# Two-layer gated cross-attention with two mixture-of-experts feed-forwards

A Trainium2 kernel in raw Bass, and a series of changes to it. Each change is traced through the code, then its result is given.

The kernel keeps the tokens in `xs` and runs `attention(0)`, a feed-forward over `E0` = 8 experts, `attention(1)`, and then a shared and a top-two routed feed-forward over `E1` = 7 experts. Each engine runs its own program, and only semaphores with running counts order one engine against another. The sync queue streams weight pieces into the slots of `raw`. For each piece the scalar engine writes the high part into `w_hi` (`hi13`, `hi2`), and gpsimd or the vector engine then subtracts it from `raw` to give `w_lo` (`lo13`, `lo2`, `lo2_first`). The tensor engine multiplies with both parts into PSUM banks, which the scalar and vector engines read back.

## The inputs

The reference program's inputs, by name, type and shape:

~~~text
x: float32 [8, 256, 256]
ctx_1024: float32 [8, 77, 256]
g_xattn: float32 [2]
g_ffn: float32 [2]
L0_xattn_Wq: float32 [256, 256]
L0_xattn_Wkv: float32 [512, 256]
L0_xattn_Wout: float32 [256, 256]
L0_xattn_bout: float32 [256]
L0_ffn_w1: float32 [8, 256, 704]
L0_ffn_w3: float32 [8, 256, 704]
L0_ffn_w2: float32 [8, 704, 256]
L1_xattn_W_q: float32 [256, 256]
L1_xattn_b_q: float32 [256]
L1_xattn_W_k: float32 [256, 256]
L1_xattn_b_k: float32 [256]
L1_xattn_W_v: float32 [256, 256]
L1_xattn_b_v: float32 [256]
L1_xattn_W_o: float32 [256, 256]
L1_xattn_b_o: float32 [256]
L1_ffn_ln_g: float32 [256]
L1_ffn_ln_b: float32 [256]
L1_ffn_Wr: float32 [256, 7]
L1_ffn_W1: float32 [7, 256, 1024]
L1_ffn_W3: float32 [7, 256, 1024]
L1_ffn_W2: float32 [7, 1024, 256]
L1_ffn_W1s: float32 [256, 1024]
L1_ffn_W3s: float32 [256, 1024]
L1_ffn_W2s: float32 [1024, 256]
~~~

## The kernel

This version passes the check below. Parts that the changes do not touch are left out, as marked.

~~~python
from contextlib import ExitStack
import numpy as np
import concourse.bass as bass
from concourse import mybir
ALU = mybir.AluOpType
ACT = mybir.ActivationFunctionType
F32 = mybir.dt.float32
F32R = mybir.dt.float32r
I32 = mybir.dt.int32
AX_X = mybir.AxisListType.X
P = 128
B, S, D = 8, 256, 256
KT = D // P
HALVES = S // P
T = B * HALVES
KV, H, HD = 77, 16, 16
HT = H // KT
SW = HT // 2 * KV
PT = -(-HT * KV // P)
PR = -(-HT * KV // PT)
E0, F0 = 8, 704
C0 = S // E0
M0 = 6
E1, F1, CAP = 7, 1024, 732
FT = F1 // P
SLOTS = E1 * CAP
TT, TR = 6, CAP // 6
HC = CAP // 2
EPS = 1e-5
PIECE = 512
Q, K, V, O = range(4)
def flamingo_program(nc, x, ctx_t, attn_w, rows, cols, gates, router_w, w_first, w_second, xe, ye, out):
    with ExitStack() as scope:
        def sem(name):
            return scope.enter_context(nc.semaphore(name))
        def psum(name, shape):
            return scope.enter_context(nc.psum_tensor(name, shape, F32))
        place = [nc.sbuf_base + (-nc.sbuf_base) % 64]
        def sb(name, shape, dt=F32):
            size = int(np.prod(shape[1:])) * 4
            t = nc.alloc_sbuf_tensor_at(name, shape, dt, offset=place[0])
            place[0] += size + (-size) % 64
            return t
# ... lines 44 to 112 left out
        best = sb("best", [P, T])
        e_dif = sb("e_dif", [P, T])
        den = sb("den", [P, T])
        gates12 = sb("gates12", [P, 2, T])
# ... lines 117 to 155 left out
        s_psum, max_done, sub_done, exp_done, sum_done, recip_done, norm_done = (
            sem(n) for n in ("s_psum", "max_done", "sub_done", "exp_done", "sum_done", "recip_done", "norm_done"))
        pt_psum, pt_ready, v_psum, v_ready, pv_psum, ot_ready, o_psum, x_new = (
            sem(n) for n in ("pt_psum", "pt_ready", "v_psum", "v_ready", "pv_psum", "ot_ready", "o_psum", "x_new"))
        x_ffn, xb_done = sem("x_ffn"), sem("xb_done")
        hi13, lo13, hi2, lo2, lo2_first = sem("hi13"), sem("lo13"), sem("hi2"), sem("lo2"), sem("lo2_first")
        gu_psum, silu_done, gu_free, hid_hi_done, hid_ready, tail_zero = (
            sem(n) for n in ("gu_psum", "silu_done", "gu_free", "hid_hi_done", "hid_ready", "tail_zero"))
# ... lines 164 to 166 left out
        yr_psum, yr_copied, y_stored = sem("yr_psum"), sem("yr_copied"), sem("y_stored")
        route, e_done, pos_psum, slots_ready = sem("route"), sem("e_done"), sem("pos_psum"), sem("slots_ready")
        scattered, rows_kept = sem("scattered"), sem("rows_kept")
        gathered = [sem(f"gathered{i}") for i in range(4)]
        added, final, stored = sem("added"), sem("final"), sem("stored")
        PIECES0 = M0 * E0
        SHARED_CHUNKS = B * S // PIECE
        EARLY = SHARED_CHUNKS // 2
        GU_SHARED = M0 * E0
        GU_ROUTED = GU_SHARED + FT * EARLY
        GU_LATE = GU_ROUTED + 2 * FT * E1
        STREAM = E1 + 2
# ... lines 179 to 188 left out
        RUNS = place_values_pieces()
        ZERO_PIECES = -(-SLOTS * D // P // (B * HALVES * D))
        def mm3(o, a_hi, a_lo, b_hi, b_lo, start, stop):
            nc.tensor.matmul(o, a_hi, b_hi, start=start, stop=False)
            nc.tensor.matmul(o, a_hi, b_lo, start=False, stop=False)
            return nc.tensor.matmul(o, a_lo, b_hi, start=False, stop=stop)
        def piece13_slot_load(x1, f):
            return E0 + (2 * x1 if f < 4 else x1) + 1
        def piece2_slot_load(x1, j):
            return E0 + 2 * x1 + 2
        def settle(eng):
            eng.wait_ge(consts, 1)
        block = scope.enter_context(nc.Block())
        @block.sync
        def _(sp):
            def load_wa(layer):
                for kt in range(KT):
                    sp.dma_start(wa[:, kt], attn_w[layer, kt]).then_inc(wa_in, 16)
                for kt in range(KT):
                    sp.dma_start(ctx_all[:, kt, :], ctx_t[kt].rearrange("p b n -> p (b n)")).then_inc(ctx_all_in, 16)
            def place_values(b, g):
                sp.wait_ge(v_ready, g + 1)
                for dt in range(KT):
                    if not isinstance(g, int) or g > 0:
                        sp.wait_ge(pv_psum, KT * g - KT + 1 + dt)
                    for tile, p, h, r, n in RUNS:
                        at = (dt * HT + h) * HD
                        sp.dma_start(v_blk[p:p + n, dt * PT + tile, h * HD:(h + 1) * HD],
                                     v_rows[r:r + n, bass.ds(b % 2, 1), at:at + HD].rearrange("p a d -> p (a d)")).then_inc(v_in[dt], 16)
            def load_ctx(b):
                sp.dma_start(ctx_b[:], ctx_t[:, :, b, :].rearrange("k p n -> p k n")).then_inc(ctx_in, 16)
            def attention_loads(layer):
                load_ctx(0)
                sp.wait_ge(v_zero, layer + 1)
                sp.wait_ge(v_psum, B * layer + 1)
                load_ctx(1)
                place_values(0, B * layer)
                with sp.Fori(1, B - 1) as b:
                    sp.wait_ge(v_psum, b + B * layer + 1)
                    load_ctx(b + 1)
                    place_values(b, b + B * layer)
                place_values(B - 1, B * layer + B - 1)
            sp.dma_start(gate[:], gates).then_inc(small_in, 16)
            sp.dma_start(row[:], rows).then_inc(small_in, 16)
            sp.dma_start(bias_cols[:], cols).then_inc(small_in, 16)
            sp.dma_start(rw[:], router_w).then_inc(small_in, 16)
            sp.dma_start(xs[:, 0:HALVES, :], x[:, 0:HALVES, :]).then_inc(x_first, 16)
            load_wa(0)
            sp.dma_start(xs[:, HALVES:, :], x[:, HALVES:, :]).then_inc(x_rest, 16)
            for m in range(M0 + 3):
                sp.dma_start(raw[:, m, :], w_first[0, m]).then_inc(raw_in[m], 16)
            sp.wait_ge(zeros, 1)
            flat = xe.rearrange("s d -> (s d)").rearrange("(p n) -> p n", p=P)
            wide, at = B * HALVES * D, 0
            while at < SLOTS * D // P:
                n = min(wide, SLOTS * D // P - at)
                sp.dma_start(flat[:, at:at + n], yh_rows[:, 0:n]).then_inc(zero_out, 16)
                at += n
            attention_loads(0)
            def gate_up_load(e, m):
                sp.wait_ge(lo13, M0 * (e - 1) + m + 1)
                sp.dma_start(raw[:, m, :], w_first[e, m]).then_inc(raw_in[m], 16)
            def down_load(e, j):
                if j == 0:
                    sp.wait_ge(lo2, e)
                else:
                    sp.wait_ge(lo2_first, 2 * (e - 1) + j)
                sp.dma_start(raw[:, M0 + j, :], w_first[e, M0 + j]).then_inc(raw_in[M0 + j], 16)
            for m in range(M0):
                gate_up_load(1, m)
            with sp.Fori(0, E0 - 2) as e:
                for m in range(M0):
                    if m < 3:
                        down_load(e + 1, m)
                    gate_up_load(e + 2, m)
            for j in range(3):
                down_load(E0 - 1, j)
            for m in range(M0):
                sp.wait_ge(lo13, M0 * (E0 - 1) + m + 1)
                sp.dma_start(raw[:, m, :], w_second[0, m]).then_inc(raw_in[m], 16)
            sp.wait_ge(x_new, B)
            load_wa(1)
            sp.wait_ge(lo2, E0)
            sp.wait_ge(lo2_first, 2 * E0)
            for f in range(M0, FT):
                sp.dma_start(raw[:, f, :], w_second[0, f]).then_inc(raw_in[f], 16)
            attention_loads(1)
            def weights(x1):
                return x1 % (STREAM - 1) if isinstance(x1, int) else x1
            def pieces2(x1):
                for j in range(4):
                    sp.wait_ge(lo13, PIECES0 + FT * x1 + j + 1)
                    sp.dma_start(raw[:, j, :], w_second[weights(x1), FT + j]).then_inc(raw_in[j], 16)
            def pieces13(x1):
                for f in range(FT):
                    if f < 4:
                        sp.wait_ge(lo2, E0 + 4 * (x1 - 1) + f + 1)
                    else:
                        sp.wait_ge(lo13, PIECES0 + FT * (x1 - 1) + f + 1)
                    sp.dma_start(raw[:, f, :], w_second[weights(x1), f]).then_inc(raw_in[f], 16)
            def load_slots(e):
                rows_e = xe[bass.ds(e * CAP, CAP), :] if not isinstance(e, int) else xe[e * CAP:(e + 1) * CAP, :]
                sp.dma_start(xe_in, rows_e.rearrange("(j p) d -> p j d", p=TR)).then_inc(xe_load, 16)
            def store_outputs(e):
                sp.wait_ge(yr_copied, TT * e + TT)
                rows_e = ye[bass.ds(e * CAP, CAP), :] if not isinstance(e, int) else ye[e * CAP:(e + 1) * CAP, :]
                sp.dma_start(rows_e.rearrange("(j p) d -> p j d", p=TR), y_out).then_inc(y_stored, 16)
            pieces2(0)
            pieces13(1)
            sp.wait_ge(scattered, 16 * 2 * T)
            load_slots(0)
            def expert_loads(e, last):
                if not last:
                    sp.wait_ge(xet_psum, 4 * e + 4)
                    load_slots(e + 1)
                pieces2(e + 1)
                pieces13(e + 2)
                store_outputs(e)
            with sp.Fori(0, E1 - 1) as e:
                expert_loads(e, False)
            expert_loads(E1 - 1, True)
            pieces2(STREAM - 1)
            for c in range(4):
                sp.wait_ge(final, 4 * c + 4)
                sp.dma_start(out[:, 4 * c:4 * c + 4, :], xs[:, 4 * c:4 * c + 4, :]).then_inc(stored, 16)
            sp.wait_ge(stored, 64)
        @block.tensor
        def _(pe):
            def transpose4(o, src):
                for kt in range(KT):
                    for h in range(HALVES):
                        last = nc.tensor.transpose(o[:, kt * S + h * P:kt * S + (h + 1) * P],
# ... lines 321 to 334 left out
            def norm_t(g):
                pe.wait_ge(xn_ready, g + 1)
                transpose4(bank[0], xn).then_inc(xnt_psum, 1)
            def norm2_t(g):
                pe.wait_ge(xn2_ready, g + 1)
                transpose4(bank[0], xn2).then_inc(xn2t_psum, 1)
# ... lines 341 to 347 left out
            def scores(g, b, u, first):
                dt, qt = divmod(u, 2)
                if not (first and u < 2):
                    pe.wait_ge(sub_done, 4 * g + u - 1)
                for hf in range(2):
# ... lines 353 to 355 left out
            def prob_transposes(g, u):
                pe.wait_ge(norm_done, 4 * g + u + 1)
                if not (isinstance(g, int) and g == 0 and u == 0):
                    pe.wait_ge(pt_ready, 8 * g + 2 * u)
                for grp, tiles in enumerate(((0, 1, 2), (3, 4))):
# ... lines 361 to 363 left out
            def weighted_values(g, dt):
                pe.wait_ge(pt_ready, 8 * g + 4 * dt + 4)
                pe.wait_ge(v_in[dt], 16 * len(RUNS) * (g + 1))
                for j in range(PT):
                    last = nc.tensor.matmul(bank[1][:, dt * S:(dt + 1) * S], v_blk[0:PR, dt * PT + j, :],
                                            prob_t[0:PR, dt * PT + j, :], start=j == 0, stop=j == PT - 1)
                last.then_inc(pv_psum, 1)
            def project_out(g):
                pe.wait_ge(ot_ready, g + 1)
# ... lines 373 to 384 left out
            def values(g):
                pe.wait_ge(ctx_in, 16 * (g + 1))
                for kt in range(KT):
                    last = nc.tensor.matmul(bank[0][0:KV, 0:D], ctx_b[:, kt, :], wa[:, kt, V, :], start=kt == 0, stop=kt == KT - 1)
                last.then_inc(v_psum, 1)
            def attention_step(layer, b, n):
                g = b + B * layer
                start = layer == 0 and n == 0
                settled = n is None or n >= 2
                pe.wait_ge(qt_ready, g + 1)
                pe.wait_ge(kb_ready, g + 1)
                scores(g, b, 0, start)
                if n != 0:
                    weighted_values(g - 1, 0)
                    prob_transposes(g - 1, 2)
                scores(g, b, 1, start)
                if n != 0:
                    prob_transposes(g - 1, 3)
                if settled:
                    pe.wait_ge(v_ready, g + 1)
                    norm2_t(g - 2)
                scores(g, b, 2, start)
                if n != 0:
                    weighted_values(g - 1, 1)
                prob_transposes(g, 0)
                if layer == 1 and settled:
                    route_logits(g - 2, b - 2)
                scores(g, b, 3, start)
                if n != B - 1:
                    if not settled:
                        pe.wait_ge(v_ready, g + 1)
                    else:
                        pe.wait_ge(stage_ready, g - 1)
                        if layer == 1:
                            pe.wait_ge(logit_done, b - 1)
                    norm_t(g + 1)
                if n != 0:
                    project_out(g - 1)
                prob_transposes(g, 1)
                if n != B - 1:
                    if n != 0:
                        pe.wait_ge(x_new, g)
                    queries(g + 1)
                    values(g + 1)
# ... lines 429 to 457 left out
            def first_layer(e):
                for m in range(M0):
                    pe.wait_ge(hi13, M0 * e + m + 1)
                    pe.wait_ge(lo13, M0 * e + m + 1)
                    pe.wait_ge(gu_free, M0 * e + m + 1)
# ... lines 463 to 470 left out
                for k in range(M0):
                    j, c = k // 2, k % 2 * D
                    pe.wait_ge(hid_ready, M0 * e + k + 1)
                    if k % 2 == 0:
                        pe.wait_ge(hi2, 3 * e + j + 1)
                        if j == 0:
                            pe.wait_ge(lo2, e + 1)
# ... lines 478 to 498 left out
            def shared_base(c):
                return GU_SHARED + FT * c if c < EARLY else GU_LATE + FT * (c - EARLY)
            def shared_gate_up(c, f):
                n = shared_base(c) + f
                pe.wait_ge(gu_free, n + 2)
                gate_up(n, f, PIECE, *([a[:, kt, c * PIECE:(c + 1) * PIECE] for kt in range(KT)] for a in (act_hi, act_lo)))
            def shared_down(c, j):
                if 4 * c + j >= 2:
                    pe.wait_ge(ys_done, 4 * c + j - 1)
                down(bank_p[j % 2][:, 0:D], j * P, P, shared_base(c) if j == 0 else None).then_inc(ys_psum, 1)
            def shared_weights(entry):
                pe.wait_ge(hi13, PIECES0 + FT * (entry + 1))
                pe.wait_ge(lo13, PIECES0 + FT * (entry + 1))
            def shared_down_weights(entry):
                pe.wait_ge(hi2, 3 * E0 + 4 * (entry + 1))
                pe.wait_ge(lo2, E0 + 4 * (entry + 1))
            def shared(c):
                for f in range(FT):
                    shared_gate_up(c, f)
                shared_down_weights(0 if c < EARLY else STREAM - 1)
                for j in range(4):
                    shared_down(c, j)
# ... lines 521 to 532 left out
            def expert(e, last_one):
                pe.wait_ge(xe_ready, 4 * e + 4)
                for hf in range(2):
                    for f in range(FT):
                        n = GU_ROUTED + 2 * FT * e + FT * hf + f
                        if hf == 0:
                            pe.wait_ge(hi13, PIECES0 + FT * (e + 1) + f + 1)
                            pe.wait_ge(lo13, PIECES0 + FT * (e + 1) + f + 1)
                        pe.wait_ge(gu_free, n + 2)
                        gate_up(n, f, HC, *([a[:, kt, hf * HC:(hf + 1) * HC] for kt in range(KT)] for a in (xe_hi, xe_lo)))
                if not last_one:
                    slots_t(e + 1)
                pe.wait_ge(hi2, 3 * E0 + 4 * (e + 1) + 4)
                pe.wait_ge(lo2, E0 + 4 * (e + 1) + 4)
                for j in range(TT):
                    pe.wait_ge(hid_ready, GU_ROUTED + 2 * FT * e + FT * (j // 3) + FT)
                    if not (isinstance(e, int) and e == 0 and j < 2):
                        pe.wait_ge(yr_copied, TT * e + j - 1)
                    down(bank_p[j % 2][0:TR, 0:D], j * TR, TR).then_inc(yr_psum, 1)
# ... lines 552 to 554 left out
            pe.wait_ge(hi_ready, B)
            with pe.Fori(0, E0) as e:
                first_layer(e)
            attention(1)
# ... lines 559 to 586 left out
        def _(act):
            def split13(slot_f, n_load, at, width=PIECE):
                act.wait_ge(raw_in[slot_f], 16 * n_load)
                nc.scalar.activation(w_hi[:, at, 0:width], raw[:, slot_f, 0:width], ACT.Copy).then_inc(hi13, 1)
            def split2(slot_j, n_load, at):
                act.wait_ge(raw_in[slot_j], 16 * n_load)
                nc.scalar.activation(w_hi[:, at, :], raw[:, slot_j, :], ACT.Copy).then_inc(hi2, 1)
            def keys(layer):
                act.wait_ge(k_psum, layer + 1)
                w = B * KV // 2
                for dt in range(KT):
                    last = nc.scalar.activation(k_t[:, dt, :].rearrange("p (h n) -> p h n", h=2), score[dt][:, :, 0:w], ACT.Identity,
                                                bias=bias_cols[:, layer, 1, dt:dt + 1])
                last.then_inc(kt_ready, 1)
            def norm_t(g):
                act.wait_ge(xnt_psum, g + 1)
                nc.scalar.activation(xn_t[:].rearrange("p k s -> p (k s)"), bank[0][:], ACT.Copy).then_inc(xnt_ready, 1)
            def norm2_t(g, first):
                act.wait_ge(xn2t_psum, g + 1)
                if not first:
                    act.wait_ge(lo_ready, g)
                    act.wait_ge(hi_ready, g)
                nc.scalar.activation(stage[:].rearrange("p k s -> p (k s)"), bank[0][:], ACT.Copy).then_inc(stage_ready, 1)
            def high(g, b):
                act.wait_ge(stage_ready, g + 1)
                nc.scalar.activation(act_hi[:, :, bass.ds(b * S, S)], stage[:], ACT.Copy).then_inc(hi_ready, 1)
            def queries(layer, g):
                act.wait_ge(q_psum, g + 1)
                for dt in range(KT):
                    last = nc.scalar.activation(q_t[:, dt, :], bank[1][:, dt * S:(dt + 1) * S], ACT.Identity,
                                                bias=bias_cols[:, layer, 0, dt:dt + 1])
                last.then_inc(qt_ready, 1)
            def exps(g, u):
                act.wait_ge(sub_done, 4 * g + u + 1)
                pv = prob[u][:, 0:HT * KV]
                nc.scalar.activation(pv, pv, ACT.Exp).then_inc(exp_done, 1)
            def probs_t(g, u):
                dt, qt = divmod(u, 2)
                for grp, (j, n) in enumerate(((0, 3), (3, 2))):
                    act.wait_ge(pt_psum, 8 * g + 2 * u + grp + 1)
                    at = dt * PT + j
                    nc.scalar.activation(prob_t[0:PR, at:at + n, qt * P:(qt + 1) * P],
                                         bank_p[grp][0:PR, 0:n * P].rearrange("p (j n) -> p j n", j=n), ACT.Copy).then_inc(pt_ready, 1)
            def out_t(g):
                act.wait_ge(pv_psum, KT * g + KT)
                nc.scalar.activation(o_t[:].rearrange("p k s -> p (k s)"), bank[1][:], ACT.Copy).then_inc(ot_ready, 1)
            def attention_step(layer, b, n):
                g = b + B * layer
                settled = n is None or n >= 2
                exps(g, 0)
                if n != 0:
                    probs_t(g - 1, 2)
                    probs_t(g - 1, 3)
                if settled:
                    norm2_t(g - 2, layer == 0 and n == 2)
                exps(g, 1)
                if settled:
                    high(g - 2, b - 2)
                exps(g, 2)
                if n != 0:
                    out_t(g - 1)
                probs_t(g, 0)
                if layer == 1 and n in (0, 1):
                    split13(M0 + n, piece13_slot_load(0, M0 + n), M0 + n)
                if layer == 0 and settled:
                    p = bass.ds(b - 2, 1)
                    nc.scalar.activation(w_hi[:, p, :], raw[:, p, :], ACT.Copy).then_inc(hi13, 1)
                if n != B - 1:
                    norm_t(g + 1)
                exps(g, 3)
                probs_t(g, 1)
                if n != B - 1:
                    queries(layer, g + 1)
            def attention(layer):
                keys(layer)
                norm_t(B * layer)
                queries(layer, B * layer)
                if layer == 1:
                    act.wait_ge(y0_psum, E0)
                attention_step(layer, 0, 0)
                attention_step(layer, 1, 1)
                if layer == 0:
                    for m in range(M0):
                        act.wait_ge(raw_in[m], 16)
                    attention_step(layer, 2, 2)
                with act.Fori(3 if layer == 0 else 2, B - 1) as b:
                    attention_step(layer, b, None)
                attention_step(layer, B - 1, B - 1)
                g = B * layer + B - 1
                probs_t(g, 2)
                norm2_t(g - 1, False)
                probs_t(g, 3)
                high(g - 1, B - 2)
                out_t(g)
                norm2_t(g, False)
                high(g, B - 1)
            def silu_of(n, buf, src, rows_n, width):
                act.wait_ge(gu_psum, n + 1)
                act.wait_ge(gu_free, n + 2)
                nc.scalar.activation(silu[0:rows_n, buf, 0:width], src, ACT.Silu).then_inc(silu_done, 1)
            def first_layer(e, i, part):
                for m in range(M0):
                    src = banks[2 + m % 3]
                    silu_of(M0 * e + m, m % 2, src[:, 0:S] if m < M0 - 1 else src[0:64, 0:S], P if m < M0 - 1 else 64, S)
                    if m < 3:
                        split2(M0 + m, e + 1, M0 + m)
                    split13(m, e + 2, m)
                act.wait_ge(y0_psum, e + 1)
                for h in range(HALVES):
                    for j in range(B // HALVES):
                        last = nc.scalar.activation(
                            yh[i * C0:(i + 1) * C0, h * (B // HALVES) + j, bass.ds(part * D, D)], bank_p[h][j * C0:(j + 1) * C0, 0:D], ACT.Copy)
                last.then_inc(y0_done, 1)
            def shared(c):
                base = GU_SHARED + FT * c if c < EARLY else GU_LATE + FT * (c - EARLY)
                for f in range(FT):
                    silu_of(base + f, f % 2, banks[2 + 2 * (f % 2)], P, PIECE)
                    if c == 0 and f == 1:
                        act.wait_ge(e_done, 1)
                        nc.scalar.activation(e_dif[:], e_dif[:], ACT.Exp).then_inc(e_done, 1)
                    if c == EARLY - 1:
                        split13(f, piece13_slot_load(1, f), f)
                    if c == EARLY and f < 4:
                        split2(f, piece2_slot_load(STREAM - 1, f), FT + f)
            def expert(e, last_one):
                for hf in range(2):
                    for f in range(FT):
                        silu_of(GU_ROUTED + 2 * FT * e + FT * hf + f, f % 2, banks[2 + 2 * (f % 2)][:, 0:HC], P, HC)
                        if hf == 0 and f < 4:
                            split2(f, piece2_slot_load(e + 1, f), FT + f)
                        if hf == 1:
                            split13(f, piece13_slot_load(e + 2, f), f)
                if not last_one:
                    slots_hi(e + 1)
            def slots_hi(e):
                for kt in range(KT):
                    for hf in range(2):
                        act.wait_ge(xet_psum, 4 * e + 2 * kt + hf + 1)
                        nc.scalar.activation(xe_hi[:, kt, hf * HC:(hf + 1) * HC], bank[hf][:, 0:HC], ACT.Copy).then_inc(xe_hi_done, 1)
            act.wait_ge(small_in, 64)
            nc.scalar.activation(tanh_gate[:], gate[:], ACT.Tanh).then_inc(tanh_done, 1)
            attention(0)
            act.wait_ge(zero_out, 16 * ZERO_PIECES)
            per = E0 // HALVES
            with act.Fori(0, HALVES) as part:
                for i in range(per):
                    first_layer(per * part + i, i, part)
            attention(1)
            for j in range(4):
                split2(j, piece2_slot_load(0, j), FT + j)
            shared(0)
            shared(1)
            slots_hi(0)
            with act.Fori(0, E1 - 1) as e:
                expert(e, False)
            expert(E1 - 1, True)
            shared(2)
            shared(3)
        @block.vector
        def _(dve):
            def carry(n):
                if not isinstance(n, int):
                    nc.vector.memset(waited[:], 0.0)
            def row_stats(src, st, st_sem, m, m_sem, g):
                for h in range(HALVES):
                    last = nc.vector.bn_stats(st[:, h, :], src(h))
                last.then_inc(st_sem, 1)
                dve.wait_ge(st_sem, g + 1)
                carry(g)
                for h in range(HALVES):
                    last = nc.vector.bn_aggr(m[:, h, :], st[:, h, :])
                last.then_inc(m_sem, 1)
            def xs_row(b, h):
                return xs[:, bass.ds(b * HALVES + h, 1), :].rearrange("p a d -> p (a d)")
            def norm_stats(layer, b, first):
                g = b + B * layer
                if layer == 0 and isinstance(b, int) and b < 2:
                    dve.wait_ge(x_rest if b else x_first, 16)
                if layer == 1:
                    dve.wait_ge(x_ffn, b + 1)
                if not first:
                    dve.wait_ge(xn_ready, g)
                carry(g)
                row_stats(lambda h: xs_row(b, h), stats, stats_done, mv, mv_done, g)
            def normalise(src, dst, m, r, r_sem, done, g):
                dve.wait_ge(r_sem, g + 1)
                for h in range(HALVES):
                    last = nc.vector.tensor_scalar(dst[:, h, :], src(h), m[:, h, 0:1], r[:, h:h + 1], ALU.subtract, ALU.mult)
                last.then_inc(done, 1)
            def norm(layer, b, first):
                g = b + B * layer
                if not first:
                    dve.wait_ge(xnt_psum, g)
                normalise(lambda h: xs_row(b, h), xn, mv, rstd, rstd_done, xn_ready, g)
            def norm2(layer, b, g, first):
                if not first:
                    dve.wait_ge(xn2t_psum, g)
                if layer == 1 and not (isinstance(b, int) and b == 0):
                    dve.wait_ge(rows_kept, b)
                normalise(lambda h: xs_row(b, h), xn2, mv2, rstd2, rstd2_done, xn2_ready if layer == 0 else y_ready, g)
            def norm3(b):
                normalise(lambda h: xn2[:, h, :], xn2, mv3, rstd3, rstd3_done, h_normed, b)
            def add_first_layer(b):
                two = xs[:, bass.ds(b * HALVES, HALVES), :].rearrange("p a d -> p (a d)")
                nc.vector.scalar_tensor_tensor(out=two, in0=yh[:, bass.ds(b, 1), :].rearrange("p a n -> p (a n)"), scalar=tanh_gate[:, 2:3], in1=two,
                                               op0=ALU.mult, op1=ALU.add).then_inc(x_ffn, 1)
            def by_head(p):
                return p[:, 0:HT * KV].rearrange("p (a h n) -> p a h n", a=2, n=KV)
# ... lines 795 to 803 left out
            def sums(g, u):
                dve.wait_ge(exp_done, 4 * g + u + 1)
                nc.vector.tensor_reduce(total[:, u], by_head(prob[u]), AX_X, ALU.add).then_inc(sum_done, 1)
                dve.wait_ge(sum_done, 4 * g + u + 1)
                nc.vector.reciprocal(recip[:, u], total[:, u]).then_inc(recip_done, 1)
# ... lines 809 to 830 left out
            def norm3_stats(b):
                dve.wait_ge(y_ready, b + 1)
                carry(b)
                row_stats(lambda h: xn2[:, h, :], stats3, stats3_done, mv3, mv3_done, b)
            def keep_logits(b):
                dve.wait_ge(logit_psum, b + 1)
                nc.vector.tensor_copy(logits[:, bass.ds(b * HALVES, HALVES), :],
                                      bank[0][:, 0:HALVES * 8].rearrange("p (h e) -> p h e", h=HALVES)).then_inc(logit_done, 1)
            def attention_step(layer, b, n):
                g = b + B * layer
                start = layer == 0 and n == 0
                settled = n is None or n >= 2
                more = n != B - 1
                max_sub(g, 0, start)
                if more:
                    if layer == 1:
                        add_first_layer(b + 1)
                    norm_stats(layer, b + 1, False)
                sums(g, 0)
                max_sub(g, 1, start)
                if more:
                    norm(layer, b + 1, False)
                max_sub(g, 2, start)
                sums(g, 1)
                if layer == 1 and settled:
                    keep_logits(b - 2)
                sums(g, 2)
                max_sub(g, 3, start)
                if n != 0:
                    add_attention(layer, b - 1, g - 1)
                    norm2_stats(b - 1, g - 1, layer == 0 and n == 1)
                sums(g, 3)
                if n != 0:
                    norm2(layer, b - 1, g - 1, layer == 0 and n == 1)
                    if layer == 1:
                        norm3_stats(b - 1)
                if more:
                    values(layer, b + 1, None if n is None else n + 1)
                if layer == 1 and n != 0:
                    norm3(b - 1)
            def clear_attention():
                for p in prob:
                    nc.vector.memset(p[:, HT * KV:], 0.0)
                nc.vector.memset(v_blk[:], 0.0).then_inc(v_zero, 1)
            def attention(layer):
                if layer == 1:
                    dve.wait_ge(y0_done, E0 + 1)
                    clear_attention()
                    dve.wait_ge(v_zero, 2)
# ... lines 880 to 907 left out
            def first_layer(e):
                for m in range(M0):
# ... lines 910 to 912 left out
                    if 2 <= m <= 3:
                        j = m - 1
                        dve.wait_ge(hi2, 3 * e + j + 1)
                        nc.vector.tensor_tensor(w_lo[:, M0 + j, :], raw[:, M0 + j, :], w_hi[:, M0 + j, :].bitcast(F32),
                                                ALU.subtract).then_inc(lo2_first, 1)
            def shared_hidden(c, f):
                n = (GU_SHARED + FT * c if c < EARLY else GU_LATE + FT * (c - EARLY)) + f
                hidden(n, f % 2, banks[2 + 2 * (f % 2) + 1], P, 0, f, PIECE)
            def shared_add(c, j):
                dve.wait_ge(ys_psum, 4 * c + j + 1)
                two = xs[:, 4 * c + j, :]
                nc.vector.scalar_tensor_tensor(out=two, in0=bank_p[j % 2][:, 0:D], scalar=tanh_gate[:, 3:4], in1=two,
                                               op0=ALU.mult, op1=ALU.add).then_inc(ys_done, 1)
            def shared(c):
                for f in range(FT):
                    shared_hidden(c, f)
                for j in range(4):
                    shared_add(c, j)
# ... lines 931 to 936 left out
            def expert(e, last_one):
# ... lines 938 to 942 left out
                for j in range(TT):
                    dve.wait_ge(yr_psum, TT * e + j + 1)
                    if j == 0 and not (isinstance(e, int) and e == 0):
                        dve.wait_ge(y_stored, 16 * e)
                    nc.vector.tensor_copy(y_out[:, j, :], bank_p[j % 2][0:TR, 0:D]).then_inc(yr_copied, 1)
            def routing_choices():
                steps = [0]
                def step(ins):
                    steps[0] += 1
                    ins.then_inc(added, 1)
                    dve.wait_ge(added, steps[0])
# ... lines 954 to 961 left out
                for c in range(2):
# ... lines 963 to 968 left out
                    if c == 0:
                        step(nc.vector.scalar_tensor_tensor(out=cand[:], in0=pick[:, 0], scalar=-3.0e38, in1=lv, op0=ALU.mult, op1=ALU.add))
                nc.vector.tensor_tensor(e_dif[:], top[:, 1, :], top[:, 0, :], ALU.subtract).then_inc(e_done, 1)
                flat = pick[:].rearrange("p c t e -> p (c t) e")
                step(nc.vector.memset(cum[0][:, 0, :], 0.0))
# ... lines 974 to 986 left out
            def routing_slots(steps):
                def step(ins):
                    steps[0] += 1
                    ins.then_inc(added, 1)
                    dve.wait_ge(added, steps[0])
# ... lines 992 to 1001 left out
                step(nc.vector.tensor_tensor(slot_get[:], slot[:], keep[:], ALU.mult))
                dve.wait_ge(e_done, 2)
                step(nc.vector.tensor_scalar(den[:], e_dif[:], 1.0, None, ALU.add))
                step(nc.vector.reciprocal(gates12[:, 0, :], den[:]))
                step(nc.vector.tensor_tensor(gates12[:, 1, :], gates12[:, 0, :], e_dif[:], ALU.mult))
                nc.vector.scalar_tensor_tensor(out=weight[:], in0=gates12[:].rearrange("p c t -> p (c t)"), scalar=tanh_gate[:, 3:4],
                                               in1=keep[:], op0=ALU.mult, op1=ALU.mult).then_inc(slots_ready, 1)
# ... lines 1009 to 1021 left out
            dve.sem_inc(y0_done, 1)
            with dve.Fori(0, E0) as e:
                first_layer(e)
            attention(1)
# ... lines 1026 to 1060 left out
        def _(pool):
# ... lines 1062 to 1091 left out
            def by_head(p):
                return p[:, 0:HT * KV].rearrange("p (a h n) -> p a h n", a=2, n=KV)
            def normalise_probs(g, u):
                pool.wait_ge(recip_done, 4 * g + u + 1)
                nc.gpsimd.tensor_tensor(by_head(prob[u]), by_head(prob[u]), recip[:, u].unsqueeze(3).to_broadcast([P, 2, HT // 2, KV]),
                                        ALU.mult).then_inc(norm_done, 1)
            def act_low(b, g):
                pool.wait_ge(hi_ready, g + 1)
                settle(pool)
                nc.gpsimd.tensor_tensor(act_lo[:, :, bass.ds(b * S, S)], stage[:], act_hi[:, :, bass.ds(b * S, S)].bitcast(F32),
                                        ALU.subtract).then_inc(lo_ready, 1)
            def low(slot_f, at):
                return nc.gpsimd.tensor_tensor(w_lo[:, at, :], raw[:, slot_f, :], w_hi[:, at, :].bitcast(F32), ALU.subtract)
            def attention_step(layer, b, n):
                g = b + B * layer
                settled = n is None or n >= 2
                more = n != B - 1
                if more:
                    rstd_of(mv, rstd, eps_done, rstd_done, g + 1, mv_done)
                normalise_probs(g, 0)
                if more:
                    keys_blocked(b + 1, g + 1)
                    add_out_bias(layer, b + 1)
                normalise_probs(g, 1)
                if settled:
                    act_low(b - 2, g - 2)
                normalise_probs(g, 2)
                if layer == 1 and n in (0, 1):
                    low13(PIECES0 + M0 + n, M0 + n, M0 + n)
                if layer == 0 and settled:
                    p = bass.ds(b - 2, 1)
                    pool.wait_ge(hi13, b - 1)
                    settle(pool)
                    nc.gpsimd.tensor_tensor(w_lo[:, p, :].rearrange("p a n -> p (a n)"), raw[:, p, :].rearrange("p a n -> p (a n)"),
                                            w_hi[:, p, :].rearrange("p a n -> p (a n)").bitcast(F32), ALU.subtract).then_inc(lo13, 1)
                if n != 0:
                    rstd_of(mv2, rstd2, eps2_done, rstd2_done, g - 1, mv2_done)
                normalise_probs(g, 3)
                if layer == 1 and n != 0:
                    rstd_of(mv3, rstd3, eps3_done, rstd3_done, b - 1, mv3_done)
                    gain_and_bias(b - 1, g - 1)
# ... lines 1133 to 1149 left out
            def low13(n, slot_f, at):
                pool.wait_ge(hi13, n + 1)
                low(slot_f, at).then_inc(lo13, 1)
            def low2(n, slot_j, at):
                pool.wait_ge(hi2, n + 1)
                low(slot_j, at).then_inc(lo2, 1)
            def first_layer(e):
                pool.wait_ge(hi2, 3 * e + 1)
                low(M0, M0).then_inc(lo2, 1)
                for m in range(M0):
                    low13(M0 * (e + 1) + m, m, m)
            def expert(e):
                for f in range(4):
                    low2(3 * E0 + 4 * (e + 1) + f, f, FT + f)
                for f in range(FT):
                    low13(PIECES0 + FT * (e + 2) + f, f, f)
            for t in (ident, before, ones):
                nc.gpsimd.memset(t[:], 1.0)
# ... lines 1168 to 1183 left out
            attention(0)
            with pool.Fori(0, E0) as e:
                first_layer(e)
            attention(1)
            for j in range(4):
                low2(3 * E0 + j, j, FT + j)
            pool.wait_ge(slots_ready, 1)
            pool.wait_ge(rows_kept, B)
# ... lines 1192 to 1198 left out
            for f in range(FT):
                low13(PIECES0 + FT + f, f, f)
            with pool.Fori(0, E1) as e:
                expert(e)
# ... lines 1203 to 1211 left out
def kernel(**inputs):
# ... lines 1213 to 1216 left out
    def pad(t, rows):
        return np.concatenate([t, np.zeros((rows - t.shape[0],) + t.shape[1:], f32)]) if t.shape[0] < rows else t
    def attention_weights(*w):
        return np.stack([m.T for m in w], 1).reshape(KT, P, 4, D)
    def gate_up_pieces(w1, w3, n):
        g, u = (w[:, :n * P].reshape(KT, P, n, P) for w in (w1, w3))
        return [np.stack([g[:, :, f], u[:, :, f]], 2).transpose(1, 0, 2, 3).reshape(P, PIECE) for f in range(n)]
    def down_pieces(w2, n):
        w = pad(w2, n * 2 * P).reshape(n, 2, P, D)
        return [w[j].transpose(1, 0, 2).reshape(P, PIECE) for j in range(n)]
# ... lines 1227 to 1236 left out
    def on_rows(*v):
        return np.broadcast_to(np.stack(v), (P, len(v), v[0].shape[0]))
    def columns(v):
        return v.reshape(KT, P).T
# ... lines 1241 to 1255 left out
    ins = [nc.dram_tensor(k, v.shape, F32, kind="ExternalInput").ap() for k, v in arrays.items()]
    xe = nc.dram_tensor("slots_in", [SLOTS, D], F32, kind="Internal").ap()
    ye = nc.dram_tensor("slots_out", [SLOTS, D], F32, kind="Internal").ap()
    out = nc.dram_tensor("out_d", [P, T, D], F32, kind="ExternalOutput").ap()
# ... lines 1260 to 1263 left out
~~~

## The check

Each version is built for the chip and then run in the instruction-level simulator with its race detector on. The run must end, and the outputs must be finite and agree with the reference within bounds. A version can fail by a data race (a PSUM bank conflict among them), a semaphore race, a deadlock, NaN or inf, wrong values, a read of memory that it has not written, or a refusal by the build. The simulator fills memory that was never written with NaN and refuses most reads of bytes that still belong to an earlier tile.

## Change 1, to the kernel above

~~~diff
--- before.py
+++ after.py
@@ -277,13 +277,16 @@
                 return x1 % (STREAM - 1) if isinstance(x1, int) else x1
             def pieces2(x1):
                 for j in range(4):
+                    sp.wait_ge(hi13, PIECES0 + FT * x1 + j + 1)
                     sp.wait_ge(lo13, PIECES0 + FT * x1 + j + 1)
                     sp.dma_start(raw[:, j, :], w_second[weights(x1), FT + j]).then_inc(raw_in[j], 16)
             def pieces13(x1):
                 for f in range(FT):
                     if f < 4:
+                        sp.wait_ge(hi2, 3 * E0 + 4 * (x1 - 1) + f + 1)
                         sp.wait_ge(lo2, E0 + 4 * (x1 - 1) + f + 1)
                     else:
+                        sp.wait_ge(hi13, PIECES0 + FT * (x1 - 1) + f + 1)
                         sp.wait_ge(lo13, PIECES0 + FT * (x1 - 1) + f + 1)
                     sp.dma_start(raw[:, f, :], w_second[weights(x1), f]).then_inc(raw_in[f], 16)
             def load_slots(e):
~~~

In `pieces2` and `pieces13` on the sync queue, this change puts a wait on `hi13` or `hi2` in front of each existing wait on `lo13` or `lo2`. Two things are to be checked: whether each `hi13` threshold counts the split that last reads the `raw` slot being reloaded, and whether `hi2` can reach each threshold in `pieces13` without the load that stands behind it.

When `pieces2(x1)` reloads slot `j`, `raw` holds gate/up piece `j` of entry `x1`, read by `split13`. `hi13` gains 6 in `attention(0)`, 48 in the eight `first_layer` calls and 2 in `attention(1)`, so entry 0 fills counts 49 to 56 and later entries add 8 each. Piece `j` of entry `x1` is count 48 + 8 * `x1` + `j` + 1, the threshold added. For `f >= 4`, `pieces13` uses the same count for entry `x1 - 1`. `low13(n, ...)` waits for `hi13` at `n + 1` before it raises `lo13`, so the `lo13` wait behind already requires it.

`hi2` stands at 24 after three `split2` per `first_layer`. Piece `f` of entry `x1 - 1` is count 24 + 4 * (`x1` - 1) + `f` + 1. That `split2` needs the load made by `pieces2(x1 - 1)`, which the sync queue issues before `pieces13(x1)`: `pieces2(0)` before `pieces13(1)`, `pieces2(e + 1)` before `pieces13(e + 2)`. `low2` waits for the same `hi2` count before `lo2` rises, so the added wait holds the queue no longer than the old one.

Verdict: it passes the check.

Result: the version passed the check.

## Change 2, to the kernel above

~~~diff
--- before.py
+++ after.py
@@ -628,7 +628,7 @@
                     nc.scalar.activation(prob_t[0:PR, at:at + n, qt * P:(qt + 1) * P],
                                          bank_p[grp][0:PR, 0:n * P].rearrange("p (j n) -> p j n", j=n), ACT.Copy).then_inc(pt_ready, 1)
             def out_t(g):
-                act.wait_ge(pv_psum, KT * g + KT)
+                act.wait_ge(pv_psum, g + 1)
                 nc.scalar.activation(o_t[:].rearrange("p k s -> p (k s)"), bank[1][:], ACT.Copy).then_inc(ot_ready, 1)
             def attention_step(layer, b, n):
                 g = b + B * layer
@@ -701,9 +701,6 @@
                 base = GU_SHARED + FT * c if c < EARLY else GU_LATE + FT * (c - EARLY)
                 for f in range(FT):
                     silu_of(base + f, f % 2, banks[2 + 2 * (f % 2)], P, PIECE)
-                    if c == 0 and f == 1:
-                        act.wait_ge(e_done, 1)
-                        nc.scalar.activation(e_dif[:], e_dif[:], ACT.Exp).then_inc(e_done, 1)
                     if c == EARLY - 1:
                         split13(f, piece13_slot_load(1, f), f)
                     if c == EARLY and f < 4:
@@ -735,6 +732,8 @@
             for j in range(4):
                 split2(j, piece2_slot_load(0, j), FT + j)
             shared(0)
+            act.wait_ge(e_done, 1)
+            nc.scalar.activation(e_dif[:], e_dif[:], ACT.Exp).then_inc(e_done, 1)
             shared(1)
             slots_hi(0)
             with act.Fori(0, E1 - 1) as e:
~~~

This change makes `out_t` wait for `pv_psum` at `g + 1` instead of `KT * g + KT`, and moves the `Exp` over `e_dif` to after `shared(0)`. Two things are to be checked: whether `pv_psum` at `g + 1` means both halves of `bank[1]` are complete for step `g`, and whether the scalar engine can finish `shared(0)` before the vector engine passes its wait for `e_done` at 2.

`weighted_values(g, dt)` fills `bank[1][:, dt * S:(dt + 1) * S]` and raises `pv_psum` once per `dt`, twice per step, so both halves of step `g` stand at 2 * `g` + 2. `out_t(0)` now waits for 1, which `weighted_values(0, 0)` alone gives. The tensor engine then issues `prob_transposes(0, 2)`, `scores` 1, `prob_transposes(0, 3)`, `scores` 2, and only then the five matmuls of `weighted_values(0, 1)`. Those need `pt_ready` at 8, from `probs_t(0, 3)`, which precedes `out_t(0)` on the scalar queue. Between the two, the scalar engine waits only on `sub_done` at 6 and 7.

So the activation reads all 512 columns of `bank[1]` with nothing ordering it after the matmuls into columns 256 to 511. The Trainium skill, "PSUM — Partial Sum Buffer", calls two engines on one bank and quadrant at once a collision, with wrong data on the chip.

The moved `Exp` puts the second `e_done` increment behind eight `silu_of` calls that need `gu_free` up to 57, a possible circle with the vector engine's wait. `attention(0)` runs before `shared(0)`, so the bank race is met first.

Verdict: it fails with a data race.

Result: the version failed with a data race.

~~~text
PsumBankConflict: PSUM bank conflict (core 0): Activation READ(bank1) and the earlier PE WRITE(bank1) both use PSUM bank 1, partitions 0-31, and nothing orders them: the earlier instruction is PE instruction #72 and engine Activation is only synchronized with PE instructions through #67. Two engines may not access one 2048-byte PSUM bank within the same 32-partition quadrant at the same time, reads included and whether or not their bytes overlap (here partitions 0-127 on PE and 0-127 on Activation): the bank is one single-ported RAM per partition and the hardware does not arbitrate. On trn2 the NEFF runs to completion and NRT reports TRAINIUM_NC_ERROR_TYPE_PSUM_COLLISION (NRT_EXEC_COMPLETED_WITH_ERR, code 1004), a colliding read can return corrupted data and a colliding Activation or DVE write is mostly dropped; measured for every pairing of a PE write, an Activation read or write and a DVE read or write in one block, clean across quadrants and across banks. Order the two with a semaphore wait, or put them on different banks. (neuron-cc's scheduler fences such pairs, in a pass concourse does not run; Tile serializes the accesses to each PSUM bank.)
[cut]
~~~

## Change 3, on top of change 1

~~~diff
--- before.py
+++ after.py
@@ -277,7 +277,6 @@
                 return x1 % (STREAM - 1) if isinstance(x1, int) else x1
             def pieces2(x1):
                 for j in range(4):
-                    sp.wait_ge(hi13, PIECES0 + FT * x1 + j + 1)
                     sp.wait_ge(lo13, PIECES0 + FT * x1 + j + 1)
                     sp.dma_start(raw[:, j, :], w_second[weights(x1), FT + j]).then_inc(raw_in[j], 16)
             def pieces13(x1):
~~~

This change takes the wait on `hi13` out of `pieces2` and leaves the wait on `lo13` there; `pieces13` keeps its waits. Two things are to be checked: whether `lo13` at its threshold implies that the scalar engine's `split13` has finished reading `raw[:, j, :]`, and whether the `hi2` and `hi13` thresholds left in `pieces13` are reached without the loads they guard.

`lo13` is raised only by gpsimd, and each raise follows a wait on `hi13` for the same count: `pool.wait_ge(hi13, b - 1)` for counts 1 to 6, then `pool.wait_ge(hi13, n + 1)` in `low13`. For entry 0, `low13` gives counts 49 to 54 in the last `first_layer` and 55 and 56 in `attention(1)`; `low13(PIECES0 + FT + f, f, f)` gives 57 to 64, and `expert(e)` eight more per trip. `lo13` at 48 + 8 * `x1` + `j` + 1 therefore means that `hi13` reached that count. The activation in `split13` carries that increment and fires it on completion, so its read of `raw[:, j, :]` is over, and gpsimd's own read with it.

In `pieces13(x1)` the `hi2` count 24 + 4 * (`x1` - 1) + `f` + 1 belongs to a `split2` fed by `pieces2(x1 - 1)`, issued earlier on the sync queue. The `hi13` count 48 + 8 * (`x1` - 1) + `f` + 1 belongs to a `split13` of entry `x1 - 1`, whose slot was filled by `pieces13(x1 - 1)` or, for entry 0, by the `w_second[0, ...]` loads. Neither needs the load behind its wait.

Verdict: it passes the check.

Result: the version passed the check.

## Change 4, to the kernel above

~~~diff
--- before.py
+++ after.py
@@ -249,6 +249,7 @@
                 sp.wait_ge(lo13, M0 * (e - 1) + m + 1)
                 sp.dma_start(raw[:, m, :], w_first[e, m]).then_inc(raw_in[m], 16)
             def down_load(e, j):
+                sp.wait_ge(hi2, 3 * (e - 1) + j + 1)
                 if j == 0:
                     sp.wait_ge(lo2, e)
                 else:
@@ -264,6 +265,7 @@
             for j in range(3):
                 down_load(E0 - 1, j)
             for m in range(M0):
+                sp.wait_ge(hi13, M0 * (E0 - 1) + m + 1)
                 sp.wait_ge(lo13, M0 * (E0 - 1) + m + 1)
                 sp.dma_start(raw[:, m, :], w_second[0, m]).then_inc(raw_in[m], 16)
             sp.wait_ge(x_new, B)
~~~

This change adds a wait on `hi2` at the head of `down_load` and a wait on `hi13` before the loads of `w_second[0, m]`. Two things are to be checked: whether `3 * (e - 1) + j + 1` counts the `split2` that last reads `raw[:, M0 + j, :]`, and whether `hi13` reaches `M0 * (E0 - 1) + m + 1` without the load that follows that wait.

In `first_layer(e)` the scalar engine calls `split2(M0 + m, e + 1, M0 + m)` for `m < 3`, so `hi2` gains three per expert and slot `M0 + j` of expert `e - 1` is count 3 * (`e` - 1) + `j` + 1. `down_load(e, j)` replaces exactly that content. The split needs `e` loads of the slot: the first one and `down_load` 1 to `e - 1`, all earlier on the queue. The old waits already imply the new one. For `j == 0`, gpsimd raises `lo2` to `e` after `pool.wait_ge(hi2, 3 * e + 1)` in its trip for expert `e - 1`. For `j` 1 and 2, the vector engine raises `lo2_first` after `dve.wait_ge(hi2, 3 * e + j + 1)` in the same trip.

`hi13` at 42 + `m` + 1 follows the 6 splits of `attention(0)` and six per `first_layer` for experts 0 to 5, so it is `split13(m, e + 2, m)` with `e` = 6. That call needs eight loads of slot `m`: the first and `gate_up_load` 1 to 7, all issued before this loop. The load of `w_second[0, m]` is the ninth, so the wait does not depend on it.

Verdict: it passes the check.

Result: the version passed the check.

## Change 5, on top of change 4

~~~diff
--- before.py
+++ after.py
@@ -265,7 +265,6 @@
             for j in range(3):
                 down_load(E0 - 1, j)
             for m in range(M0):
-                sp.wait_ge(hi13, M0 * (E0 - 1) + m + 1)
                 sp.wait_ge(lo13, M0 * (E0 - 1) + m + 1)
                 sp.dma_start(raw[:, m, :], w_second[0, m]).then_inc(raw_in[m], 16)
             sp.wait_ge(x_new, B)
~~~

This change removes the wait on `hi13` before the loads of `w_second[0, m]` and keeps the wait on `lo13`. Two things are to be checked: whether `lo13` at `M0 * (E0 - 1) + m + 1` implies that the scalar engine has finished reading `raw[:, m, :]`, and whether the `hi2` wait that stays in `down_load` is met without the load it guards.

The loop keeps `sp.wait_ge(lo13, M0 * (E0 - 1) + m + 1)`, which is 43 to 48. On gpsimd, `lo13` gains 6 in `attention(0)` and six per `first_layer`, so these counts come from its trip 6, where `low13(M0 * (e + 1) + m, m, m)` first waits for `hi13` at 43 + `m`. That `hi13` count is raised by `split13(m, e + 2, m)` in the scalar engine's expert 6, the last activation to read the old `raw[:, m, :]`, and the increment fires when that activation completes. gpsimd's own subtraction raises `lo13` on completion too. Both readers are finished when the load is issued.

`down_load(e, j)` waits for `hi2` at 3 * (`e` - 1) + `j` + 1, the `split2` of slot `M0 + j` for expert `e - 1`. Its `raw_in` wait is 16 * `e`: the first load of the slot plus `down_load` 1 to `e - 1`, which precede this one on the queue. `lo2` at `e` and `lo2_first` at 2 * (`e` - 1) + `j` follow waits on that same `hi2` count, so the queue stops no longer than it would for them.

Verdict: it passes the check.

Result: the version passed the check.
